# A change to a kernel

A Trainium2 kernel in raw Bass. Each change is traced through the code before it is run; then its result is given, and at the end why.

## The inputs

From the reference program:

~~~python
kernel_name = 'mk_macaron_d1_jaxref_r4_9d4e77'
~~~

The reference program's inputs, by name, type and shape:

~~~text
L0_attn_x: float32 [8, 512, 256]
L0_attn_weight: float32 [4096, 256]
L0_ffn_wqkv: float32 [2, 256, 1536]
L0_ffn_q_scale: float32 [2, 64]
L0_ffn_k_scale: float32 [2, 64]
L0_ffn_wo: float32 [2, 512, 256]
L0_ffn_ln_g: float32 [2, 256]
L0_ffn_ln_b: float32 [2, 256]
L0_ffn_w1: float32 [2, 256, 1364]
L0_ffn_b1: float32 [2, 1364]
L0_ffn_w2: float32 [2, 682, 256]
L0_ffn_b2: float32 [2, 256]
~~~

## The kernel

This version passes the check below. Parts that the changes do not touch are left out, as marked.

~~~python
from contextlib import ExitStack
import numpy as np
import concourse.bass as bass
from concourse import mybir
ALU = mybir.AluOpType
ACT = mybir.ActivationFunctionType
AX = mybir.AxisListType
F32 = mybir.dt.float32
F32R = mybir.dt.float32r
P = 128
B, N, D = 8, 512, 256
NT = N // P
KD = D // P
HEADS, DH = 8, 64
PAIRS = HEADS // 2
INNER = HEADS * DH
HID = int(D * 4 * 2 / 3)
FJ = HID // P
HR = HID - FJ * P
QK_SCALE = 8.0
EPS = 1e-5
LAYERS = 2
ROUNDS = LAYERS * B
GH = 16
GS = D // GH
# ... lines 26 to 32 left out
def rotary_tables():
    f = np.float32
    half = np.arange(0, DH, 2, dtype=f)
# ... lines 36 to 40 left out
    power = (t - f(N // 2)) / f(P // 2)
# ... lines 42 to 50 left out
def build(nc, ctx, x, g_w, wqkv, q_scale, k_scale, wo, ln_g, ln_b, w1, b1, w2, b2, tables, out):
    def sb(name, shape, dt=F32, c=ctx):
        return c.enter_context(nc.sbuf_tensor(name, shape, dt))
    def sem(name):
        return ctx.enter_context(nc.semaphore(name))
    def need(eng, s, value):
        if isinstance(value, int) and value <= 0:
            return
        eng.wait_ge(s, value)
    def need_apart(eng, *waits):
        for s, v in waits:
            need(eng, s, v)
            eng.sem_inc(S["apart"], 1)
    def f32(ap):
        return ap.bitcast(F32)
    stream = nc.dram_tensor("stream", (2 * ROUNDS, N, D), F32, kind="Internal").ap()
    x_mid = nc.dram_tensor("x_mid", (2, B, N, D), F32, kind="Internal").ap()
    def tokens(ap, row):
        if isinstance(row, int):
            return ap[row].rearrange("(t p) d -> p t d", p=P)
        return ap[bass.ds(row, 1)].rearrange("o (t p) d -> p (o t) d", p=P)
    ident = sb("ident", [P, P])
    mask = sb("mask", [P, 2 * P])
    minus_half = sb("minus_half", [P, 2 * HEADS])
# ... lines 75 to 78 left out
    wqkv_s = [sb(f"wqkv_{s}", [P, KD, 3 * INNER], F32R) for s in ("hi", "lo")]
    wo_s = [sb(f"wo_{s}", [P, PAIRS, D], F32R) for s in ("hi", "lo")]
    w1_s = [sb(f"w1_{s}", [P, KD, 2 * HID], F32R) for s in ("hi", "lo")]
    w2_s = [sb(f"w2_{s}", [P, FJ + 1, D], F32R) for s in ("hi", "lo")]
# ... lines 83 to 99 left out
    hT = [sb(f"hT_{s}", [P, KD, N], F32R, ffn_mem) for s in ("hi", "lo")]
    nT = [sb(f"nT_{s}", [P, KD, N], F32R, ffn_mem) for s in ("hi", "lo")]
    turned_qk = sb("turned_qk", [P, 2, 2, INNER], c=ffn_mem)
    m1 = [[turned_qk[:, w, r, :] for r in range(2)] for w in range(2)]
    qT = sb("qT", [P, PAIRS, N], c=ffn_mem)
    kT = sb("kT", [P, PAIRS, N], c=ffn_mem)
    v_s = [sb(f"v_{s}", [P, NT, PAIRS, 3 * DH], F32R, ffn_mem) for s in ("hi", "lo")]
    pT = [sb(f"pT_{s}", [P, 2, 7 * P], F32R, ffn_mem) for s in ("hi", "lo")]
    oT = [sb(f"oT_{s}", [P, 2, N], F32R, ffn_mem) for s in ("hi", "lo")]
    gate = sb("gate", [P, 2, N], c=ffn_mem)
    hid = sb("hid", [P, 2, N], c=ffn_mem)
    hid_r = sb("hid_r", [P, N], c=ffn_mem)
# ... lines 112 to 118 left out
    st = sb("st", [P, NT, 2, 6], c=ffn_mem)
    mv = sb("mv", [P, NT, 2], c=ffn_mem)
    ve = sb("ve", [P, NT], c=ffn_mem)
    rs = sb("rs", [P, NT], c=ffn_mem)
# ... lines 123 to 142 stand in the diff
    TB = [psum[:, 2, :], psum[:, 3, :]]
    AV = psum[:, 4, :]
    UB = psum[:, 5, :]
    ACC = [psum[:, 6, :], psum[:, 7, :]]
    names = """apart consts x0_in x0_stats x0_var x0_rs x0_z stage
        w_in0 w_in1 w_hi w_lo w_small rope_ok bias_mm bias_ok
        x_in x_stored shift_in xold_in
        pe_z pe_qkv pe_qk_t pe_s pe_p pe_av pe_wo pe_n pe_w1 pe_w2
        act_x act_z act_sq act_v act_qk act_exp act_p act_av act_n act_gate act_u
# ... lines 152 to 158 stand in the diff
        eng.drain().then_inc(S["stage"], 1)
        eng.wait_ge(S["stage"], 5 * (k + 1))
    block = ctx.enter_context(nc.Block())
    def rounds(eng, call, prep, a_round, w_a, w_f, last_f):
        n0 = call * ROUNDS
# ... lines 164 to 166 left out
        a_round(n0, f=None, final=False, nxt="first")
        a_round(n0 + 1, f=n0, final=False, nxt="loop0")
        with eng.Fori(n0 + 2, n0 + B) as n:
            a_round(n, f=n - 1, final=False, nxt="loop0")
        w_a(2 * call + 1)
        a_round(n0 + B, f=n0 + B - 1, final=False, nxt="loop1")
        w_f(2 * call + 1)
        with eng.Fori(n0 + B + 1, n0 + ROUNDS - 1) as n:
            a_round(n, f=n - 1, final=True, nxt="loop1")
        a_round(n0 + ROUNDS - 1, f=n0 + ROUNDS - 2, final=True, nxt=None)
        last_f(n0 + ROUNDS - 1)
# ... lines 178 to 182 left out
        return stage * (W_A + W_F) + (G_CHUNKS if stage >= 2 else 0)
    G_BASE = 2 * (W_A + W_F)
    CHUNK_DMAS = [1, 1, 1, 1, 1, 3] * 2 + [1] * G_CHUNKS + [1, 1, 1, 1, 1, 3] * 2
    def chunk_in(eng, k):
# ... lines 187 to 192 stand in the diff
            sp.dma_start(x_all[:, b * NT:(b + 1) * NT, :], tokens(x, b)).then_inc(S["x0_in"], 16)
        for b in range(B):
            sp.wait_ge(S["x0_z"], NT * (b + 1))
            sp.dma_start(tokens(stream, b), x_all[:, b * NT:(b + 1) * NT, :]).then_inc(S["x0_in"], 16)
        sp.wait_ge(S["x0_in"], 16 * 2 * B)
        stage_end(sp, 0)
        def chunk(k, dst_src):
            if k >= 2:
                sp.wait_ge(S["w_lo"], k - 1)
            for dst, src in dst_src:
                sp.dma_start(dst, src).then_inc(S[f"w_in{k % 2}"], 16)
        def w_a(stage):
            l, k = stage % LAYERS, w_base(stage)
            if stage:
                sp.wait_ge(S["pe_p"], 2 * HEADS * B * stage)
                sp.wait_ge(S["pe_s"], 2 * HEADS * B * stage)
            sp.dma_start(rope[:], tables).then_inc(S["w_small"], 16)
            for i, ap in enumerate((q_scale, k_scale)):
# ... lines 211 to 215 left out
        def w_f(stage):
            l, k = stage % LAYERS, w_base(stage) + W_A
            if stage % LAYERS:
                sp.wait_ge(S["pe_p"], 2 * HEADS * (B * stage + 1))
                sp.wait_ge(S["dve_w2"], 2 * B * stage)
# ... lines 221 to 223 left out
            for c in range(2):
                lo = HID * (1 - c)
# ... lines 226 to 235 left out
        def prep(n, stored):
# ... lines 237 to 239 left out
            need_apart(sp, *waits)
            sp.dma_start(xnext[:], tokens(stream, n)).then_inc(S["x_in"], 16)
        def f_part(m, final):
# ... lines 243 to 245 left out
            sp.dma_start(nrm[1:P, :, P:D], xmid[0:P - 1, :, P:D]).then_inc(S["shift_in"], 16)
            sp.dma_start(nrm[0:1, 1:NT, P:D], xmid[P - 1:P, 0:NT - 1, P:D]).then_inc(S["shift_in"], 16)
            return final
        def f_tail(m, final, call):
            if final:
                need_apart(sp, (S["pe_n"], KD * (m + 1)))
                before = x if call == 0 else x_mid[1]
                sp.dma_start(nrm[:], tokens(before, m - call * ROUNDS - B)).then_inc(S["xold_in"], 16)
            need_apart(sp, (S["dve_w2"], 2 * m + 2))
            if final:
                after = x_mid[0] if call == 0 else out
                sp.dma_start(tokens(after, m - call * ROUNDS - B), xmid[:]).then_inc(S["x_stored"], 16)
            else:
                sp.dma_start(tokens(stream, m + B), xmid[:]).then_inc(S["x_stored"], 16)
        for call in range(2):
            def a_round(n, f, final, nxt, call=call):
                if f is not None:
                    f_part(f, final)
                if nxt:
                    prep(n + 1, {"first": None, "loop0": 16 * (n - 1), "loop1": 16 * (n - 6)}[nxt])
                if f is not None:
# ... lines 267 to 270 left out
                sp.wait_ge(S["x_stored"], 16 * (m + 1))
                stage_end(sp, 1 + 2 * call)
            rounds(sp, call, prep, a_round, w_a, w_f, last_f)
            if call == 0:
# ... lines 275 to 287 stand in the diff
        nc.gpsimd.memset(ident[:], 0.0)
        nc.gpsimd.memset(mask[:], 0.0)
        nc.gpsimd.memset(half0[:], -0.5)
        nc.gpsimd.memset(minus_half[:], -0.5).then_inc(S["consts"], 1)
        pool.wait_ge(S["consts"], 1)
        nc.gpsimd.affine_select(out=ident[:], in_=ident[:], compare_op=ALU.not_equal, fill=1.0, base=0,
# ... lines 294 to 300 left out
        nc.gpsimd.tensor_tensor(rs0[:], ve0[:], half0[:], ALU.pow).then_inc(S["x0_rs"], 1)
# ... lines 302 to 308 left out
        def phase1(n, m):
            for step in PHASE1:
                kind, i = step[0], int(step[1])
                if kind == "k" and n is not None:
                    r = i % 2
                    pool.wait_ge(S["dve_rope"], 2 * (NT * n + i) + 1)
                    nc.gpsimd.tensor_tensor(m1[0][r], m1[0][r], m2[0][r], ALU.add).then_inc(S["pool_q"], 1)
                    pool.wait_ge(S["dve_rope"], 2 * (NT * n + i) + 2)
                    nc.gpsimd.tensor_tensor(m1[1][r], m1[1][r], m2[1][r], ALU.add).then_inc(S["pool_m"], 1)
# ... lines 318 to 324 left out
                    nc.gpsimd.tensor_tensor(kv, kv, rinv[:, i, HEADS:2 * HEADS].unsqueeze(2).to_broadcast([P, HEADS, DH]),
                                            ALU.mult).then_inc(S["pool_k"], 1)
                if m is None:
                    continue
                if kind == "v" and i == 0:
                    pool.wait_ge(S["dve_var"], m + 1)
                    nc.gpsimd.tensor_tensor(rs[:], ve[:], minus_half[:, 0:NT], ALU.pow).then_inc(S["pool_rs"], 1)
                if kind == "u":
                    hr, s = (hid[:, i % 2, :], P) if i < FJ else (hid_r[0:HR + 1, :], HR + 1)
                    pool.wait_ge(S["act_u"], (FJ + 1) * m + i + 1)
                    nc.gpsimd.tensor_tensor(pT[1][0:s, i % 2, 0:N], hr, f32(pT[0][0:s, i % 2, 0:N]), ALU.subtract
                                            ).then_inc(S["pool_u"], 1)
        def a_round(n, f, final, nxt):
            phase1(n, f)
            for h in range(HEADS):
                need_apart(pool, (S["dve_rz"], HEADS * n + h + 1))
                for i in range(NT):
                    a = P if i == 0 else 0
                    last = nc.gpsimd.tensor_scalar(probs[:, h % 3, i, a:], probs[:, h % 3, i, a:], rz[:, h, i:i + 1],
                                                   1.0, ALU.mult, ALU.mult)
                last.then_inc(S["pool_n"], 1)
        for call in range(2):
            def last_f(m, call=call):
                phase1(None, m)
# ... lines 349 to 367 stand in the diff
        copy = nc.scalar.copy
        stage_end(act, 0)
        def split_hi(k, outs):
            chunk_in(act, k)
            for o, i, scale in outs:
                if scale is None:
                    last = copy(o, i)
# ... lines 375 to 377 left out
        def w_a(stage):
            k = w_base(stage)
            need(act, S["pe_qkv"], 12 * B * stage)
            need(act, S["pe_wo"], PAIRS * B * stage)
            for kt in range(KD):
                split_hi(k + kt, [(wqkv_s[0][:, kt, :], WBUF[(k + kt) % 2], None)])
            split_hi(k + 2, [(wo_s[0][:].rearrange("p k d -> p (k d)"), WBUF[(k + 2) % 2][:, 0:PAIRS * D], None)])
# ... lines 385 to 395 left out
        def prep(n, stored):
            need(act, S["pe_qkv"], 12 * n)
            for half in range(KD):
                act.wait_ge(S["pe_z"], KD * n + half + 1)
                if half == 0:
                    copy(hT[0][:, 0, :], TB[0]).then_inc(S["act_z"], 1)
                else:
                    copy(hT[0][:, 1, 1:N], TB[1][:, 0:N - 1]).then_inc(S["act_z"], 1)
        def phase1(n, m):
            tb = 0
            for step in PHASE1:
                kind, i = step[0], int(step[1])
                if n is not None:
                    if kind == "q" and i == 0:
                        act.wait_ge(S["x_in"], 16 * (n + 1))
                        need(act, S["dve_wo"], 2 * n)
                        copy(xin[:], xnext[:]).then_inc(S["act_x"], 1)
# ... lines 413 to 425 left out
                    if kind in "QK":
# ... lines 427 to 429 left out
                        copy((qT, kT)[w][:, :, i * P:(i + 1) * P],
                             TB[(2 * i + w) % 2].rearrange("p (a q) -> p a q", a=PAIRS)).then_inc(S["act_qk"], 1)
                if m is not None:
                    if kind == "n":
                        need(act, S["pe_w1"], 12 * m)
                        for half in range(KD):
                            act.wait_ge(S["pe_n"], KD * m + half + 1)
                            copy(nT[0][:, half, :], TB[half]).then_inc(S["act_n"], 1)
# ... lines 438 to 444 left out
                    if kind == "u":
# ... lines 446 to 451 left out
                        copy(pT[0][0:s, i % 2, 0:N], hr).then_inc(S["act_u"], 1)
        def a_round(n, f, final, nxt):
            phase1(n, f)
            for s in range(SLOTS):
                if 0 <= s - 2 < HEADS:
                    h = s - 2
                    for half in range(2):
# ... lines 459 to 464 left out
                        copy(pT[0][:, h % 2, half * 4 * P:half * 4 * P + w], TB[half][:, 0:w]).then_inc(S["act_p"], 1)
                if s in AV_OUT:
# ... lines 467 to 470 left out
                    copy(oT[0][:, p % 2, :], AV).then_inc(S["act_av"], 1)
# ... lines 472 to 483 left out
        for call in range(2):
# ... lines 485 to 487 left out
            rounds(act, call, prep, a_round, w_a, w_f, last_f)
            if call == 0:
                for c in range(G_CHUNKS):
                    k = G_BASE + c
# ... lines 492 to 527 stand in the diff
        V = nc.vector
        for b in range(B):
            dve.wait_ge(S["x0_in"], 16 * B)
            for t in range(b * NT, (b + 1) * NT):
                V.bn_stats(st0[:, t, :], x_all[:, t, :]).then_inc(S["x0_stats"], 1)
        dve.wait_ge(S["x0_stats"], B * NT)
        for t in range(B * NT):
            V.bn_aggr(mv0[:, t, :], st0[:, t, :]).then_inc(S["x0_stats"], 1)
        dve.wait_ge(S["x0_stats"], 2 * B * NT)
        V.tensor_scalar(ve0[:], mv0[:, :, 1], EPS, None, ALU.add).then_inc(S["x0_var"], 1)
        dve.wait_ge(S["x0_rs"], 1)
        for t in range(B * NT):
            V.tensor_scalar(x_all[:, t, :], x_all[:, t, :], mv0[:, t, 0:1], rs0[:, t:t + 1], ALU.subtract, ALU.mult
                            ).then_inc(S["x0_z"], 1)
        stage_end(dve, 0)
        def split_lo(k, outs):
            dve.wait_ge(S["w_hi"], k + 1)
            for lo, hi, i, scale in outs:
# ... lines 546 to 590 left out
        def phase1(n, m, final):
            for step in PHASE1:
                kind, i = step[0], int(step[1])
                if n is not None:
                    if kind in "qk":
# ... lines 596 to 601 left out
                        src = RB[(3 * i + w) % 2]
# ... lines 603 to 610 left out
                    if kind == "v":
                        dve.wait_ge(S["act_v"], NT * n + i + 1)
                        v3 = [v[:, i].rearrange("p a (s d) -> p a s d", s=3)[:, :, ::2, :] for v in v_s]
                        V.tensor_tensor(v3[1], RB[(3 * i + 2) % 2].rearrange("p (a s d) -> p a s d", a=PAIRS, s=2),
                                        f32(v3[0]), ALU.subtract).then_inc(S["dve_v"], 1)
# ... lines 616 to 622 left out
                if m is not None:
                    if kind == "v" and i == 0:
                        need(dve, S["pe_n"], KD * m)
                        V.memset(nrm[0:1, 0, P:D], 0.0).then_inc(S["dve_st"], 1)
# ... lines 627 to 639 left out
                        V.tensor_scalar(ve[:], mv[:, :, 1], EPS, None, ALU.add).then_inc(S["dve_var"], 1)
# ... lines 641 to 653 left out
                    if kind == "a":
# ... lines 655 to 658 left out
                        V.scalar_tensor_tensor(hr, UB[0:s, :], b1t[0:s, 2 * i + 1:2 * i + 2], gate[0:s, i % 2, :],
                                               ALU.add, ALU.mult).then_inc(S["dve_hid"], 1)
                    if kind == "w" and i == FJ:
# ... lines 662 to 668 left out
                        if final:
                            dve.wait_ge(S["xold_in"], 16 * finals(m))
                            dve.wait_ge(S["dve_add"], 2 * finals(m))
                            for b in range(2):
                                xv = xmid[:, 2 * b:2 * b + 2, :].rearrange("p t d -> p (t d)")
                                V.scalar_tensor_tensor(xv, xv, 0.5, nrm[:, 2 * b:2 * b + 2, :].rearrange("p t d -> p (t d)"),
                                                       ALU.mult, ALU.add).then_inc(S["dve_w2"], 1)
        def a_round(n, f, final, nxt):
# ... lines 677 to 680 left out
            V.tensor_scalar(rq[:, 1], rinv[:, :, 0:HEADS], -QK_SCALE, None, ALU.mult).then_inc(S["dve_rq"], 1)
            for s in range(-1, SLOTS):
# ... lines 683 to 686 left out
                if 0 <= s - 2 < HEADS:
                    h = s - 2
                    for half in range(2):
                        dve.wait_ge(S["act_p"], 2 * (HEADS * n + h) + half + 1)
                        a, w = half * 4 * P, (4 - half) * P
                        V.tensor_tensor(pT[1][:, h % 2, a:a + w], TB[half][:, 0:w], f32(pT[0][:, h % 2, a:a + w]),
                                        ALU.subtract).then_inc(S["dve_p"], 1)
# ... lines 694 to 698 left out
                if s + 1 < HEADS:
                    h = s + 1
                    for half in range(2):
# ... lines 702 to 706 left out
                        need_apart(dve, *waits)
# ... lines 708 to 716 left out
                    V.tensor_tensor(nb[:, h, :], mx[:, h, :], rq[:, 1, :, h], ALU.mult).then_inc(S["dve_nb"], 1)
# ... lines 718 to 721 left out
            if f is not None:
                dve.wait_ge(S["x_stored"], 16 * n)
            for b in range(2):
                V.tensor_tensor(xmid[:, 2 * b:2 * b + 2, :].rearrange("p t d -> p (t d)"), ACC[b],
                                xin[:, 2 * b:2 * b + 2, :].rearrange("p t d -> p (t d)"), ALU.add
                                ).then_inc(S["dve_wo"], 1)
        for call in range(2):
            def finals(m, call=call):
                return m + 1 - B * (call + 1)
# ... lines 731 to 733 left out
            rounds(dve, call, prep, a_round, w_a, w_f, last_f)
            if call == 0:
                for c in range(G_CHUNKS):
                    k = G_BASE + c
# ... lines 738 to 809 stand in the diff
        mm, turn = nc.tensor.matmul, nc.tensor.transpose
        stage_end(pe, 0)
        def three(out_, lhs, rhs, start, stop, **kw):
            mm(out_, lhs[0], rhs[0], start=start, stop=False, **kw)
            mm(out_, lhs[1], rhs[0], start=False, stop=False, **kw)
            return mm(out_, lhs[0], rhs[1], start=False, stop=stop, **kw)
        def w_a(stage):
            weights_done(pe, w_base(stage) + W_A)
        def w_f(stage):
# ... lines 819 to 822 left out
            need(pe, S["dve_hid"], (FJ + 1) * B * stage)
            for j in range(FJ + 1):
                s = P if j < FJ else HR
                for c in range(2):
                    lo = HID * (1 - c) + j * P
# ... lines 828 to 841 left out
        def phase1(n, m):
            for step in PHASE1:
# ... lines 844 to 877 left out
                if m is not None:
# ... lines 879 to 885 left out
                    if kind in "ga":
# ... lines 887 to 894 left out
                        lo = HID * (1 - c) + i * P
# ... lines 896 to 910 left out
        def a_round(n, f, final, nxt):
            phase1(n, f)
            for s in range(-1, SLOTS):
# ... lines 914 to 950 left out
                if 0 <= s - 3 < HEADS:
# ... lines 952 to 958 left out
                    for j in range(NT):
                        w = 2 * P if j < NT - 1 else P
                        last = three(AV[:, j * P:j * P + w], [v[:, j, p, c:c + P] for v in v_s],
                                     [x_[:, h % 2, 2 * j * P:2 * j * P + w] for x_ in pT],
                                     h % 2 == 0 and j == 0, h % 2 == 1 and j == NT - 1, skip_group_check=True)
                    last.then_inc(S["pe_av"], 1)
                if s in AV_OUT:
                    p = AV_OUT.index(s)
                    pe.wait_ge(S["dve_av"], PAIRS * n + p + 1)
                    if p == 0 and f is not None:
                        pe.wait_ge(S["dve_w2"], 2 * (f + 1))
                    for t in range(NT):
                        last = three(ACC[t // 2][:, (t % 2) * D:(t % 2 + 1) * D],
                                     [o[:, p % 2, t * P:(t + 1) * P] for o in oT], [w_[:, p, :] for w_ in wo_s],
                                     p == 0 and t % 2 == 0, p == PAIRS - 1, skip_group_check=True)
                    last.then_inc(S["pe_wo"], 1)
        for call in range(2):
            def last_f(m, call=call):
                phase1(None, m)
                stage_end(pe, 1 + 2 * call)
# ... lines 979 to 1030 stand in the diff
def kernel(**inputs):
    import concourse.bacc as bacc
    from concourse.bass_utils import run_bass_kernel_spmd
    nc = bacc.Bacc("TRN2", target_bir_lowering=False, num_devices=1)
# ... lines 1035 to 1041 left out
    args.append(nc.dram_tensor("out", (B, N, D), F32, kind="ExternalOutput").ap())
# ... lines 1043 to 1045 left out
~~~

## The check

Each version is built for the chip and then run in the instruction-level simulator with its race detector on. The run must end, and the outputs must be finite and agree with the reference within bounds. A version can fail by a data race, a semaphore race, a deadlock, NaN or inf, wrong values, a read of memory that it has not written, or a refusal by the build. The simulator fills memory that was never written with NaN and refuses most reads of bytes that still belong to an earlier tile. The race detector takes semaphore waits and drains, with what follows from them, as order. Queue order serves between TensorE's matmuls and transposes, except in the row-tile case below; on another engine it does not order a compute instruction's write after an earlier compute instruction's read, whatever the distance. It also counts as data races, when nothing orders them, two engines on one PSUM bank and 32-partition quadrant, reads included; two matmuls from different row tiles of one tiling mode into one bank and quadrant; and two Pool instructions in which different Q7 cores both read or both write the same 16 partitions, the cores being counted from each operand's start partition. A wait on an engine's compute instruction covers its earlier compute instructions. Most reads of SBUF or PSUM bytes last written under another tensor's name are refused, padding included.

## Change 1, to the kernel above

~~~diff
--- before.py
+++ after.py
@@ -123,20 +123,24 @@
     ffn_mem.close()
     glb_mem = ExitStack()
     gw = [sb(f"gw_{s}", [P, GH * KD, D], F32R, glb_mem) for s in ("hi", "lo")]
-    gx = sb("gx", [P, NT, D], c=glb_mem)
-    gy = [sb(f"gy_{s}", [P, NT, D], F32R, glb_mem) for s in ("hi", "lo")]
+    gx = [sb(f"gx{r}", [P, NT, D], c=glb_mem) for r in range(2)]
+    flat_w1, flat_w2 = [[w_[:].rearrange("p k d -> p (k d)") for w_ in ws] for ws in (w1_s, w2_s)]
+    gy0 = [sb(f"gy_{s}", [P, NT, D], F32R, glb_mem)[:] for s in ("hi", "lo")]
+    gy = [gy0, [w_[:, 0:NT * D].rearrange("p (t d) -> p t d", d=D) for w_ in flat_w2]]
+    goT = [[w_[:, r * KD * N:(r + 1) * KD * N].rearrange("p (c n) -> p c n", n=N) for w_ in flat_w1]
+           for r in range(2)]
     ga = raw[:, 0:2 * NT * GH * GS].rearrange("p (s t h c g) -> p s t h c g", s=2, t=NT, h=GH // 4, c=4)
     gaT = sb("gaT", [P, 2, 2, N], F32R, glb_mem)
     ge = sb("ge", [P, 4, N], c=glb_mem)
     ges = [sb(f"ge_{s}", [P, 4, N], F32R, glb_mem) for s in ("hi", "lo")]
-    goT = [sb(f"goT_{s}", [P, KD, N], F32R, glb_mem) for s in ("hi", "lo")]
     gz = sb("gz", [P, GH, NT], c=glb_mem)
     grz = sb("grz", [P, GH, NT], c=glb_mem)
     gst = sb("gst", [P, NT, 6], c=glb_mem)
     gmv = sb("gmv", [P, NT, 2], c=glb_mem)
     gve = sb("gve", [P, NT], c=glb_mem)
     grs = sb("grs", [P, NT], c=glb_mem)
-    gn = ge[:, 0:2, :].rearrange("p a (b d) -> p (a b) d", d=D)
+    gn = sb("gn", [P, NT, D], c=glb_mem)
+    gout = sb("gout", [P, NT, D], c=glb_mem)
     glb_mem.close()
     psum = ctx.enter_context(nc.psum_tensor("psum", [P, 8, N], F32))
     RB = [psum[:, 0, :], psum[:, 1, :]]
@@ -152,7 +156,7 @@
         dve_z dve_rope dve_sum dve_ssq dve_v dve_rq dve_add dve_red dve_s dve_nb dve_rz dve_p dve_av dve_wo
         dve_st dve_mv dve_var dve_n dve_nlo dve_hid dve_w2
         pool_r pool_q pool_m pool_k pool_n pool_rs pool_u
-        g_in g_out g_st g_mv g_var g_rs g_y g_yhi g_ylo g_pack g_t g_tc g_s g_exp g_hi g_lo g_o g_ohi g_olo
+        g_in g_sum g_out g_st g_mv g_var g_rs g_y g_yhi g_ylo g_pack g_t g_tc g_s g_exp g_hi g_lo g_o g_ohi g_olo
         g_rz g_w g_acc g_st2 g_mv2 g_var2 g_rs2 g_z""".split()
     S = {n: sem(n) for n in names}
     def stage_end(eng, k):
@@ -187,6 +191,27 @@
         eng.wait_ge(S[f"w_in{k % 2}"], 16 * sum(CHUNK_DMAS[k % 2:k + 1:2]))
     def weights_done(eng, k):
         eng.wait_ge(S["w_lo"], k)
+    G_STEPS = GH * NT
+    def sequences(eng, body):
+        body(0, 0, "first")
+        with eng.Fori(0, B // 2 - 1) as pair:
+            body(2 * pair + 1, 1, "middle")
+            body(2 * pair + 2, 0, "middle")
+        body(B - 1, 1, "last")
+    def steps(which, tail):
+        return range(G_STEPS + (tail if which == "last" else 0))
+    def back(b, r, which, k, lag):
+        if k >= lag:
+            return (b, r, k - lag) if k - lag < G_STEPS else (None, None, None)
+        return (None, None, None) if which == "first" else (b - 1, 1 - r, k - lag + G_STEPS)
+    LAG_O = 2
+    LAG_W = LAG_O + NT
+    LAG_OUT = 5 - (NT - 1)
+    LAG_ADD = 11 - (NT - 1)
+    LAG_END = LAG_ADD + 1
+    TAIL = LAG_END + 4
+    NEXT_ST, NEXT_VAR, NEXT_POW, NEXT_N, NEXT_HI, NEXT_LO = 24, 26, 26, 28, 30, 32
+    END_ST, END_VAR, END_POW, END_N = LAG_END, LAG_END + 1, LAG_END + 1, LAG_END + 3
     @block.sync
     def _(sp):
         for b in range(B):
@@ -275,13 +300,23 @@
                 for c in range(G_CHUNKS):
                     chunk(G_BASE + c, [(WBUF[(G_BASE + c) % 2][:, 0:G_COLS * D].rearrange("p (k d) -> p k d", d=D),
                                         g_w[c * G_COLS * P:(c + 1) * G_COLS * P, :].rearrange("(k p) d -> p k d", p=P))])
-                with sp.Fori(0, B) as b:
-                    sp.dma_start(gx[:], tokens(x_mid[0], b)).then_inc(S["g_in"], 16)
+                for b in range(2):
+                    sp.dma_start(gx[b][:], tokens(x_mid[0], b)).then_inc(S["g_in"], 16)
+                def store(b, r):
                     need_apart(sp, (S["g_acc"], NT * GH * (b + 1)))
-                    sp.dma_start(tokens(x_mid[1], b), gx[:]).then_inc(S["g_out"], 16)
-                    need_apart(sp, (S["g_z"], NT * (b + 1)))
-                    sp.dma_start(tokens(stream, b + ROUNDS), gn[:]).then_inc(S["g_out"], 16)
-                    need_apart(sp, (S["g_out"], 32 * (b + 1)))
+                    sp.dma_start(tokens(x_mid[1], b), gx[r][:]).then_inc(S["g_sum"], 16)
+                    need_apart(sp, (S["g_z"], b + 1))
+                    sp.dma_start(tokens(stream, b + ROUNDS), gout[:]).then_inc(S["g_out"], 16)
+                def sequence(b, r, which):
+                    if which != "first":
+                        store(b - 1, 1 - r)
+                        if which != "last":
+                            need_apart(sp, (S["g_sum"], 16 * b))
+                            sp.dma_start(gx[1 - r][:], tokens(x_mid[0], b + 1)).then_inc(S["g_in"], 16)
+                sequences(sp, sequence)
+                store(B - 1, 1)
+                sp.wait_ge(S["g_sum"], 16 * B)
+                sp.wait_ge(S["g_out"], 16 * B)
                 stage_end(sp, 2)
     @block.gpsimd
     def _(pool):
@@ -349,19 +384,24 @@
                 stage_end(pool, 1 + 2 * call)
             rounds(pool, call, prep, a_round, w_a, w_f, last_f)
             if call == 0:
-                with pool.Fori(0, B) as b:
-                    pool.wait_ge(S["g_var"], b + 1)
-                    nc.gpsimd.tensor_tensor(grs[:], gve[:], minus_half[:, 0:NT], ALU.pow).then_inc(S["g_rs"], 1)
-                    for h in range(GH):
-                        for t in range(NT):
-                            k = h * NT + t
-                            pool.wait_ge(S["g_hi"], GH * NT * b + k + 1)
-                            if k >= 4:
-                                pool.wait_ge(S["g_o"], GH * NT * b + k - 3)
+                def power(s_in, s_out, b):
+                    pool.wait_ge(S[s_in], b + 1)
+                    nc.gpsimd.tensor_tensor(grs[:], gve[:], minus_half[:, 0:NT], ALU.pow).then_inc(S[s_out], 1)
+                def sequence(b, r, which):
+                    for k in steps(which, TAIL):
+                        if k < G_STEPS:
+                            pool.wait_ge(S["g_hi"], G_STEPS * b + k + 1)
+                            if which != "first" or k >= 4:
+                                pool.wait_ge(S["g_o"], KD * (G_STEPS * b + k - 3))
                             nc.gpsimd.tensor_tensor(ges[1][:, k % 4, :], ge[:, k % 4, :], f32(ges[0][:, k % 4, :]),
                                                     ALU.subtract).then_inc(S["g_lo"], 1)
-                    pool.wait_ge(S["g_var2"], b + 1)
-                    nc.gpsimd.tensor_tensor(grs[:], gve[:], minus_half[:, 0:NT], ALU.pow).then_inc(S["g_rs2"], 1)
+                        if k == NEXT_POW and which != "last":
+                            power("g_var", "g_rs", b + 1)
+                        c, _, kk = back(b, r, which, k, END_POW)
+                        if kk == G_STEPS - 1:
+                            power("g_var2", "g_rs2", c)
+                power("g_var", "g_rs", 0)
+                sequences(pool, sequence)
                 stage_end(pool, 2)
     @block.scalar
     def _(act):
@@ -492,36 +532,43 @@
                     split_hi(k, [(gw[0][:, c * G_COLS:(c + 1) * G_COLS, :].rearrange("p k d -> p (k d)"),
                                   WBUF[k % 2][:, 0:G_COLS * D], None)])
                 weights_done(act, G_BASE + G_CHUNKS)
-                with act.Fori(0, B) as b:
+                def y_hi(b, r):
                     act.wait_ge(S["g_y"], b + 1)
-                    copy(gy[0][:].rearrange("p t d -> p (t d)"), gn.rearrange("p t d -> p (t d)")).then_inc(S["g_yhi"], 1)
-                    def turned(pp):
-                        for side in range(2):
-                            act.wait_ge(S["g_t"], GH * b + 2 * pp + side + 1)
-                            if pp >= 2:
-                                act.wait_ge(S["g_s"], GH * NT * b + 8 * (pp - 1))
-                            copy(gaT[:, pp % 2, side, :], TB[side]).then_inc(S["g_tc"], 1)
-                    def out_hi(h):
-                        act.wait_ge(S["g_o"], NT * (GH * b + h) + NT)
-                        if h >= 1:
-                            act.wait_ge(S["g_w"], GH * b + h)
-                        for c in range(KD):
-                            copy(goT[0][:, c, :], psum[:, 4 + c, :]).then_inc(S["g_ohi"], 1)
-                    turned(0)
-                    for k in range(GH * NT + 2):
-                        if k % 8 == 2 and k // 8 + 1 < GH // 2:
-                            turned(k // 8 + 1)
-                        if k < GH * NT:
+                    need(act, S["g_o"], KD * G_STEPS * (b - 1))
+                    copy(gy[r][0].rearrange("p t d -> p (t d)"), gn[:].rearrange("p t d -> p (t d)")
+                         ).then_inc(S["g_yhi"], 1)
+                def turned(b, pp):
+                    for side in range(2):
+                        act.wait_ge(S["g_t"], GH * b + 2 * pp + side + 1)
+                        need(act, S["g_s"], G_STEPS * b + 8 * (pp - 1))
+                        copy(gaT[:, pp % 2, side, :], TB[side]).then_inc(S["g_tc"], 1)
+                def sequence(b, r, which):
+                    for k in steps(which, TAIL):
+                        if k % 8 == 2 and k < G_STEPS:
+                            pp = k // 8 + 1
+                            if pp < GH // 2:
+                                turned(b, pp)
+                            elif which != "last":
+                                turned(b + 1, 0)
+                        if k < G_STEPS:
                             h, t = k // NT, k % NT
-                            act.wait_ge(S["g_s"], GH * NT * b + k + 1)
-                            if k == 0:
-                                act.wait_ge(S["g_ylo"], b + 1)
-                            if k >= 4:
-                                act.wait_ge(S["g_lo"], GH * NT * b + k - 3)
+                            act.wait_ge(S["g_s"], G_STEPS * b + k + 1)
+                            if which != "first" or k >= 4:
+                                act.wait_ge(S["g_lo"], G_STEPS * b + k - 3)
                             nc.scalar.activation(ge[:, k % 4, :], RB[k % 2], ACT.Exp, scale=GSCALE,
                                                  accum_out=gz[:, h, t:t + 1]).then_inc(S["g_exp"], 1)
-                        if k >= 5 and (k - 5) % 4 == 0:
-                            out_hi((k - 5) // 4)
+                        c, _, kk = back(b, r, which, k, LAG_OUT)
+                        if kk is not None and kk % NT == NT - 1:
+                            h = kk // NT
+                            for half in range(KD):
+                                act.wait_ge(S["g_o"], KD * (NT * (GH * c + h) + NT - 1) + half + 1)
+                                need(act, S["g_w"], GH * c + h - 1)
+                                copy(goT[h % 2][0][:, half, :], psum[:, 4 + half, :]).then_inc(S["g_ohi"], 1)
+                        if k == NEXT_HI and which != "last":
+                            y_hi(b + 1, 1 - r)
+                y_hi(0, 0)
+                turned(0, 0)
+                sequences(act, sequence)
                 stage_end(act, 2)
     @block.vector
     def _(dve):
@@ -738,72 +785,95 @@
                     g2 = [g[:, c * G_COLS:(c + 1) * G_COLS, :].rearrange("p k d -> p (k d)") for g in gw]
                     split_lo(k, [(g2[1], g2[0], WBUF[k % 2][:, 0:G_COLS * D], None)])
                 dve.wait_ge(S["w_lo"], G_BASE + G_CHUNKS)
-                with dve.Fori(0, B) as b:
-                    def norm(src, sems, done):
-                        st_, mv_, var_, rs_ = sems
-                        for t in range(NT):
-                            last = V.bn_stats(gst[:, t, :], src[:, t, :])
-                        last.then_inc(S[st_], 1)
-                        need_apart(dve, (S[st_], b + 1))
-                        for t in range(NT):
-                            last = V.bn_aggr(gmv[:, t, :], gst[:, t, :])
-                        last.then_inc(S[mv_], 1)
-                        dve.wait_ge(S[mv_], b + 1)
-                        V.tensor_scalar(gve[:], gmv[:, :, 1], EPS, None, ALU.add).then_inc(S[var_], 1)
-                        dve.wait_ge(S[rs_], b + 1)
-                        for t in range(NT):
-                            last = V.tensor_scalar(gn[:, t, :], src[:, t, :], gmv[:, t, 0:1], grs[:, t:t + 1],
-                                                   ALU.subtract, ALU.mult)
-                            if done == "g_z":
-                                last.then_inc(S["g_z"], 1)
-                        if done != "g_z":
-                            last.then_inc(S[done], 1)
-                    dve.wait_ge(S["g_in"], 16 * (b + 1))
-                    norm(gx, ("g_st", "g_mv", "g_var", "g_rs"), "g_y")
+                def statistics(b, src, s_st, s_mv):
+                    for t in range(NT):
+                        last = V.bn_stats(gst[:, t, :], src[:, t, :])
+                    last.then_inc(S[s_st], 1)
+                    need_apart(dve, (S[s_st], b + 1))
+                    for t in range(NT):
+                        last = V.bn_aggr(gmv[:, t, :], gst[:, t, :])
+                    last.then_inc(S[s_mv], 1)
+                def variance(b, s_mv, s_var):
+                    dve.wait_ge(S[s_mv], b + 1)
+                    V.tensor_scalar(gve[:], gmv[:, :, 1], EPS, None, ALU.add).then_inc(S[s_var], 1)
+                def normalise(b, dst, src, s_rs, done):
+                    dve.wait_ge(S[s_rs], b + 1)
+                    for t in range(NT):
+                        last = V.tensor_scalar(dst[:, t, :], src[:, t, :], gmv[:, t, 0:1], grs[:, t:t + 1],
+                                               ALU.subtract, ALU.mult)
+                    last.then_inc(S[done], 1)
+                def y_lo(b, r):
                     dve.wait_ge(S["g_yhi"], b + 1)
-                    dve.wait_ge(S["g_y"], b + 1)
-                    V.tensor_tensor(gy[1][:].rearrange("p t d -> p (t d)"), gn.rearrange("p t d -> p (t d)"),
-                                    f32(gy[0][:].rearrange("p t d -> p (t d)")), ALU.subtract).then_inc(S["g_ylo"], 1)
+                    V.tensor_tensor(gy[r][1].rearrange("p t d -> p (t d)"), gn[:].rearrange("p t d -> p (t d)"),
+                                    f32(gy[r][0].rearrange("p t d -> p (t d)")), ALU.subtract).then_inc(S["g_ylo"], 1)
+                def pack(b, r, quarter):
                     dve.wait_ge(S["g_ylo"], b + 1)
-                    def add_head(h):
-                        dve.wait_ge(S["g_w"], GH * b + h + 1)
-                        dve.wait_ge(S["g_rz"], GH * b + h + 1)
-                        if h:
-                            dve.wait_ge(S["g_acc"], NT * (GH * b + h))
-                        for t in range(NT):
-                            V.scalar_tensor_tensor(gx[:, t, :], ACC[t // 2][:, (t % 2) * D:(t % 2 + 1) * D],
-                                                   grz[:, h, t:t + 1], gx[:, t, :], ALU.mult, ALU.add
-                                                   ).then_inc(S["g_acc"], 1)
-                    def pack(quarter):
-                        if quarter:
-                            dve.wait_ge(S["g_t"], GH * b + 4 * quarter)
-                        cols = slice(quarter * 4 * GS, (quarter + 1) * 4 * GS)
-                        for side, parts in enumerate(((0, 1, 0, 1), (0, 0, 1, 1))):
-                            for c, part in enumerate(parts):
-                                last = V.tensor_copy(ga[:, side, :, :, c, :],
-                                                     f32(gy[part][:, :, cols]).rearrange("p t (h g) -> p t h g", g=GS))
-                        last.then_inc(S["g_pack"], 1)
-                    pack(0)
-                    for k in range(GH * NT + 8):
-                        if k < GH * NT:
-                            dve.wait_ge(S["g_exp"], GH * NT * b + k + 1)
-                            if k >= 4:
-                                dve.wait_ge(S["g_o"], GH * NT * b + k - 3)
+                    need(dve, S["g_t"], GH * b + 4 * quarter)
+                    cols = slice(quarter * 4 * GS, (quarter + 1) * 4 * GS)
+                    for side, parts in enumerate(((0, 1, 0, 1), (0, 0, 1, 1))):
+                        for c, part in enumerate(parts):
+                            last = V.tensor_copy(ga[:, side, :, :, c, :],
+                                                 f32(gy[r][part][:, :, cols]).rearrange("p t (h g) -> p t h g", g=GS))
+                    last.then_inc(S["g_pack"], 1)
+                def sequence(b, r, which):
+                    for k in steps(which, TAIL):
+                        if k < G_STEPS:
+                            dve.wait_ge(S["g_exp"], G_STEPS * b + k + 1)
+                            if which != "first" or k >= 4:
+                                dve.wait_ge(S["g_o"], KD * (G_STEPS * b + k - 3))
                             V.tensor_copy(ges[0][:, k % 4, :], ge[:, k % 4, :]).then_inc(S["g_hi"], 1)
-                        if k % 16 == 4 and k // 16 < 3:
-                            pack(k // 16 + 1)
-                        if k >= 5 and (k - 5) % 4 == 0 and (k - 5) // 4 < GH:
-                            h = (k - 5) // 4
+                        if k % 16 == 4 and k < G_STEPS:
+                            quarter = k // 16 + 1
+                            if quarter < 4:
+                                pack(b, r, quarter)
+                            elif which != "last":
+                                pack(b + 1, 1 - r, 0)
+                        c, _, kk = back(b, r, which, k, LAG_OUT)
+                        if kk is not None and kk % NT == NT - 1:
+                            h = kk // NT
                             V.reciprocal(grz[:, h, :], gz[:, h, :]).then_inc(S["g_rz"], 1)
-                            for c in range(KD):
-                                dve.wait_ge(S["g_ohi"], KD * (GH * b + h) + c + 1)
-                                V.tensor_tensor(goT[1][:, c, :], psum[:, 4 + c, :], f32(goT[0][:, c, :]), ALU.subtract
-                                                ).then_inc(S["g_olo"], 1)
-                        if k >= 11 and (k - 11) % 4 == 0 and (k - 11) // 4 < GH:
-                            h = (k - 11) // 4
-                            add_head(h)
-                    dve.wait_ge(S["g_acc"], GH * NT * (b + 1))
-                    norm(gx, ("g_st2", "g_mv2", "g_var2", "g_rs2"), "g_z")
+                            for half in range(KD):
+                                dve.wait_ge(S["g_ohi"], KD * (GH * c + h) + half + 1)
+                                V.tensor_tensor(goT[h % 2][1][:, half, :], psum[:, 4 + half, :],
+                                                f32(goT[h % 2][0][:, half, :]), ALU.subtract).then_inc(S["g_olo"], 1)
+                        c, q, kk = back(b, r, which, k, LAG_ADD)
+                        if kk is not None and kk % NT == NT - 1:
+                            h = kk // NT
+                            dve.wait_ge(S["g_w"], GH * c + h + 1)
+                            dve.wait_ge(S["g_rz"], GH * c + h + 1)
+                            need(dve, S["g_acc"], NT * (GH * c + h))
+                            for t in range(NT):
+                                V.scalar_tensor_tensor(gx[q][:, t, :], ACC[t // 2][:, (t % 2) * D:(t % 2 + 1) * D],
+                                                       grz[:, h, t:t + 1], gx[q][:, t, :], ALU.mult, ALU.add
+                                                       ).then_inc(S["g_acc"], 1)
+                        c, q, kk = back(b, r, which, k, END_ST)
+                        if kk == G_STEPS - 1:
+                            dve.wait_ge(S["g_acc"], NT * GH * (c + 1))
+                            statistics(c, gx[q], "g_st2", "g_mv2")
+                        c, q, kk = back(b, r, which, k, END_VAR)
+                        if kk == G_STEPS - 1:
+                            variance(c, "g_mv2", "g_var2")
+                        c, q, kk = back(b, r, which, k, END_N)
+                        if kk == G_STEPS - 1:
+                            need(dve, S["g_out"], 16 * c)
+                            normalise(c, gout, gx[q], "g_rs2", "g_z")
+                        if which != "last":
+                            if k == NEXT_ST:
+                                dve.wait_ge(S["g_in"], 16 * (b + 2))
+                                statistics(b + 1, gx[1 - r], "g_st", "g_mv")
+                            if k == NEXT_VAR:
+                                variance(b + 1, "g_mv", "g_var")
+                            if k == NEXT_N:
+                                normalise(b + 1, gn, gx[1 - r], "g_rs", "g_y")
+                            if k == NEXT_LO:
+                                y_lo(b + 1, 1 - r)
+                dve.wait_ge(S["g_in"], 16 * 2)
+                statistics(0, gx[0], "g_st", "g_mv")
+                variance(0, "g_mv", "g_var")
+                normalise(0, gn, gx[0], "g_rs", "g_y")
+                y_lo(0, 0)
+                pack(0, 0, 0)
+                sequences(dve, sequence)
                 stage_end(dve, 2)
     @block.tensor
     def _(pe):
@@ -979,52 +1049,55 @@
             rounds(pe, call, prep, a_round, w_a, w_f, last_f)
             if call == 0:
                 weights_done(pe, G_BASE + G_CHUNKS)
-                with pe.Fori(0, B) as b:
-                    def turn_pair(pp):
-                        pe.wait_ge(S["g_pack"], 4 * b + pp // 2 + 1)
-                        for side in range(2):
-                            if pp:
-                                pe.wait_ge(S["g_tc"], GH * b + 2 * (pp - 1) + side + 1)
-                            for t in range(NT):
-                                last = turn(TB[side][:, t * P:(t + 1) * P],
-                                            ga[:, side, t, 2 * (pp % 2):2 * (pp % 2) + 2].rearrange("p h c g -> p (h c g)"),
-                                            ident[:])
-                            last.then_inc(S["g_t"], 1)
-                    def project(h):
-                        pe.wait_ge(S["g_olo"], KD * (GH * b + h) + 2)
-                        if h:
-                            pe.wait_ge(S["g_acc"], NT * (GH * b + h))
+                def turn_pair(b, pp):
+                    pe.wait_ge(S["g_pack"], 4 * b + pp // 2 + 1)
+                    for side in range(2):
+                        need(pe, S["g_tc"], GH * b + 2 * (pp - 1) + side + 1)
                         for t in range(NT):
-                            for c in range(KD):
-                                last = three(ACC[t // 2][:, (t % 2) * D:(t % 2 + 1) * D],
-                                             [o[:, c, t * P:(t + 1) * P] for o in goT], [g[:, h * KD + c, :] for g in gw],
-                                             t % 2 == 0 and c == 0, c == KD - 1, skip_group_check=True)
-                        last.then_inc(S["g_w"], 1)
-                    turn_pair(0)
-                    for k in range(GH * NT + 2):
-                        if k % 8 == 1 and k // 8 + 1 < GH // 2:
-                            turn_pair(k // 8 + 1)
-                        if k < GH * NT:
+                            last = turn(TB[side][:, t * P:(t + 1) * P],
+                                        ga[:, side, t, 2 * (pp % 2):2 * (pp % 2) + 2].rearrange("p h c g -> p (h c g)"),
+                                        ident[:])
+                        last.then_inc(S["g_t"], 1)
+                def sequence(b, r, which):
+                    for k in steps(which, TAIL):
+                        if k % 8 == 1 and k < G_STEPS:
+                            pp = k // 8 + 1
+                            if pp < GH // 2:
+                                turn_pair(b, pp)
+                            elif which != "last":
+                                turn_pair(b + 1, 0)
+                        if k < G_STEPS:
                             h, t = k // NT, k % NT
                             rows = slice((h % 2) * 4 * GS, (h % 2 + 1) * 4 * GS)
                             if k % 8 == 0:
                                 pe.wait_ge(S["g_tc"], GH * b + 2 * (h // 2) + 2)
-                            if k >= 2:
-                                pe.wait_ge(S["g_exp"], GH * NT * b + k - 1)
+                            if which != "first" or k >= 2:
+                                pe.wait_ge(S["g_exp"], G_STEPS * b + k - 1)
                             mm(RB[k % 2], gaT[rows, (h // 2) % 2, 0, t * P:(t + 1) * P], gaT[rows, (h // 2) % 2, 1, :],
                                start=True, stop=True).then_inc(S["g_s"], 1)
-                        if k >= 2:
-                            h, t = (k - 2) // NT, (k - 2) % NT
-                            pe.wait_ge(S["g_lo"], GH * NT * b + k - 1)
-                            if t == 0 and h:
-                                need(pe, S["g_olo"], KD * (GH * b + h))
-                            for c in range(KD):
-                                last = three(psum[:, 4 + c, :], [y[:, t, c * P:(c + 1) * P] for y in gy],
-                                             [e[:, (k - 2) % 4, :] for e in ges], t == 0, t == NT - 1)
-                            last.then_inc(S["g_o"], 1)
-                            if t == NT - 1 and h:
-                                project(h - 1)
-                    project(GH - 1)
+                        c, q, kk = back(b, r, which, k, LAG_O)
+                        if kk is not None:
+                            h, t = kk // NT, kk % NT
+                            pe.wait_ge(S["g_lo"], G_STEPS * c + kk + 1)
+                            for half in range(KD):
+                                if t == 0:
+                                    need(pe, S["g_olo"], KD * (GH * c + h - 1) + half + 1)
+                                three(psum[:, 4 + half, :], [y[:, t, half * P:(half + 1) * P] for y in gy[q]],
+                                      [e[:, kk % 4, :] for e in ges], t == 0, t == NT - 1).then_inc(S["g_o"], 1)
+                        c, _, kk = back(b, r, which, k, LAG_W)
+                        if kk is not None and kk % NT == NT - 1:
+                            h = kk // NT
+                            need(pe, S["g_acc"], NT * (GH * c + h))
+                            for half in range(KD):
+                                pe.wait_ge(S["g_olo"], KD * (GH * c + h) + half + 1)
+                                for t in range(NT):
+                                    last = three(ACC[t // 2][:, (t % 2) * D:(t % 2 + 1) * D],
+                                                 [o[:, half, t * P:(t + 1) * P] for o in goT[h % 2]],
+                                                 [g[:, h * KD + half, :] for g in gw],
+                                                 t % 2 == 0 and half == 0, half == KD - 1, skip_group_check=True)
+                            last.then_inc(S["g_w"], 1)
+                turn_pair(0, 0)
+                sequences(pe, sequence)
                 stage_end(pe, 2)
 INPUTS = ["L0_attn_x", "L0_attn_weight", "L0_ffn_wqkv", "L0_ffn_q_scale", "L0_ffn_k_scale", "L0_ffn_wo",
           "L0_ffn_ln_g", "L0_ffn_ln_b", "L0_ffn_w1", "L0_ffn_b1", "L0_ffn_w2", "L0_ffn_b2"]
~~~

### Trace

1. Hunks in order.
   - Buffers: `gx` becomes two tensors. `gy[1]` is a view of `w2_s` and `goT` two slots in `w1_s`; `gn` and `gout` are new; the `goT` tensor goes.
   - Semaphore list: `g_sum` is added.
   - Helpers: `sequences` (0, then pairs 1..6, then 7), `back` and the lag constants.
   - SP: double-buffered loads, with stores one sequence late.
   - Pool: `power` and lags; `g_o` now counts by KD.
   - ACT: `y_hi`, `turned`, alternating `goT` slot (banks 2..5).
   - DVE: norms, packs and adds move to steps inside neighbouring sequences.
   - PE: pair 0 of the next sequence is turned early; `project` moves to lag 6 with `half` outermost (banks 6, 7).

2. Shapes. HID = 682, so flat `w1_s` has 2*1364 = 2728 columns and `goT` takes 2*1024 = 2048. Flat `w2_s` has 6*256 = 1536, and `gy[1]` takes 1024. Both fit and are F32R, and the views only split the free dimension, so partitions stay in dim 0.

3. Are live weights destroyed? Call 0 ends in `stage_end(pe, 1 + 2 * call)`, a drain plus a five-engine barrier. `CHUNK_DMAS` lists both weight sets again after the G chunks, so call 1 reloads them. The first `w_f` call of `rounds` is left out. Names stay `w1_s`/`w2_s` on both sides, and columns 1024.. of `w2_s` are untouched.

4. Space per partition. The new group is gw 64, gx 8, gy 8, gaT 8, ge 8, ges 16, gn 4, gout 4 KiB, plus about 0.7: near 120.7, against 116.7 before. Permanent printed tensors are about 66.8 KiB. `raw`, `WBUF` and others are in left-out lines, so no total can be formed. Growth is 4 KiB and remains an open risk.

5. Loop arithmetic. `Fori(0, 3)` gives b = 1..6 with r = 1, 0, 1, 0, 1, 0; the last is b = 7, r = 1. `back` at k < lag gives b-1, 1-r, kk = k-lag+64. LAG_O 2, LAG_W 6, LAG_OUT 2, LAG_ADD 8, LAG_END 9, TAIL 13. The last sequence runs to k = 76; its END_N falls at 63+12 = 75, inside. No task is lost.

6. `ges` slots. Writers at step k wait for `KD * (G_STEPS * b + k - 3)`. PE increments twice per step, so this means step k-4 is complete in both halves. At b = 1, k = 0 it is 122 = 2*61, sequence 0 steps 0..60, and slot 0 was last read at step 60. `ge` is freed by `g_lo` 64b+k-3 on the same slot arithmetic. Scores wait `g_exp` 64b+k-1, freeing RB[k%2], which also orders row tiles 0 and 64 in one bank.

7. Banks 4 and 5. For head h, half, PE waits `g_olo` `KD * (GH * c + h - 1) + half + 1`: exactly that half of the previous head. DVE's subtraction waited `g_ohi`, so both readers are done. ACT waits `KD*(4h'+3)+half+1`, with h' = GH*c+h: for h' = 0, half 0 this is 7, and PE's order is six increments for t = 0..2, then the first half. Can PE write bank 5 while ACT reads bank 4? Yes, and those are different banks.

8. `goT` slots. ACT's write waits `g_w` GH*c+h-1, so head h-2 is projected; that covers PE reads and, through `g_olo`, DVE's read. At c = b, h = 0, slot 0 was used by head 14 of b-1, and the wait is 16b-1, which includes head 14. DVE's low half follows through `g_ohi`.

9. Banks 6 and 7. With `half` outermost, t = 0, half 0 starts and clears bank 6. Then t = 1 finds clear bits and overwrites; half 1 adds to both. By the Trainium skill's PSUM page, `first_mm` clears the bank's bits, not its data, so one start per bank is right for disjoint columns. Bank 7 is the same from t = 2. PE waits `g_acc` 4(16c+h), so previous adds have read the bank.

10. `ga` and `gaT`. `pack(b+1, 1-r, 0)` at k = 52 waits `g_t` 16(b+1), all pairs turned; the last is turned at PE step 49. PE turns the next pair 0 at k = 57, waiting `g_tc` 16b+15+side, pair 7 copied out. ACT at 58 waits `g_s` 64b+56, which frees slot 0 of pair 6. Pair 1 at k = 2 waits 64b, freeing slot 1.

11. `gy` and `gn`. `y_hi(b+1)` at k = 30 waits `g_o` 128b, so sequence b-1, which last used that half, is finished. DVE's old packs are covered by `g_y`. The low write follows `g_yhi`. `gn` is rewritten at k = 28 after `y_lo` reads; `pack` waited `g_ylo` at 52 of the previous sequence, closing the same-engine write after read.

12. Shared `gst`, `gmv`, `gve`, `grs`. Ends of b-1 fall at k = 8, 9, 9, 11, the next norm at 24, 26, 26, 28. Does `bn_aggr` at 24 overtake normalise at 11? DVE's wait for exp 24 implies `g_lo` of step 20, hence DVE's copy 20, which covers step 11. The k = 8 statistics are covered likewise against step 28 of the sequence before. Pool rewrites `grs` only after a variance issued after the reader. `grz` is likewise far apart, through `g_exp`.

13. `gx` and DMA. Two first loads share `g_in`, but the first wait is for 32, both. Load 2 is issued after `g_acc` 64 and `g_z` 1, and DVE passed 32 before that. For b = 1, DVE waits 48 at k = 24. Load 3 is issued only after the adds of sequence 1 end in sequence 2, so no later increment can meet 48. Overwriting gx[0] follows `g_sum` 16 and `g_z` 1, hence after the store and the normalise read.

14. `gout` and `g_out`. DVE waits 16c, and store c is issued after `g_z` c+1, which is after that wait. At pair 0, c = 0 is an expression, so `need` emits a wait for 0, met at once. `g_sum` increments alternate with their waits; the final two are summed to 128.

15. Cycles. Head h: PE output at 4h+5, ACT and DVE copies 4h+5, projection 4h+9, add 4h+11. Projection needs add h-1 at DVE 4h+7, and that needs projection h-1 at PE 4h+5. At a boundary, head 15 projects at PE step 5, adds at DVE 7, and head 0 projects at 9. Norm steps: DVE 9, Pool 9, DVE 11; DVE 26, Pool 26, DVE 28, ACT 30, DVE 32. DVE 24 needs SP's load, released by `g_z` at DVE 11. Each points backwards, or to an earlier place in one step.

16. Weighing. No ordering or value fault was found. The riskiest new access is the reload of `gx[1 - r]`, closed by `need_apart(sp, (S["g_sum"], 16 * b))` together with the preceding `g_z` wait in `store`. The remaining doubts are the 4 KiB of growth with hidden tensors and the left-out reload of `w1_s`/`w2_s`. The forecast is a pass, with a build refusal for space as the chief alternative.

Verdict before the run: it passes the check (chance of passing: 80 in 100).

### Result

The version passed the check.

## Why change 1 passed

A near version failed with a semaphore race:

~~~text
SemaphoreRace: DVE (I-13787) waits for semaphore $170 g_out >= 224, which can be met by SP (I-377) (incremented it to 208), SP (I-380) (incremented it to 224) and also by SP (I-380) (incremented it to 224), SP (I-383) (incremented it to 240): on hardware the wait may pass after either.
~~~

From that version to this one:

~~~diff
--- before.py
+++ after.py
@@ -157,5 +157,5 @@
         dve_st dve_mv dve_var dve_n dve_nlo dve_hid dve_w2
         pool_r pool_q pool_m pool_k pool_n pool_rs pool_u
-        g_in g_out g_st g_mv g_var g_rs g_y g_yhi g_ylo g_pack g_t g_tc g_s g_exp g_hi g_lo g_o g_ohi g_olo
+        g_in g_sum g_out g_st g_mv g_var g_rs g_y g_yhi g_ylo g_pack g_t g_tc g_s g_exp g_hi g_lo g_o g_ohi g_olo
         g_rz g_w g_acc g_st2 g_mv2 g_var2 g_rs2 g_z""".split()
     S = {n: sem(n) for n in names}
@@ -305,5 +305,5 @@
                 def store(b, r):
                     need_apart(sp, (S["g_acc"], NT * GH * (b + 1)))
-                    sp.dma_start(tokens(x_mid[1], b), gx[r][:]).then_inc(S["g_out"], 16)
+                    sp.dma_start(tokens(x_mid[1], b), gx[r][:]).then_inc(S["g_sum"], 16)
                     need_apart(sp, (S["g_z"], b + 1))
                     sp.dma_start(tokens(stream, b + ROUNDS), gout[:]).then_inc(S["g_out"], 16)
@@ -312,9 +312,10 @@
                         store(b - 1, 1 - r)
                         if which != "last":
-                            need_apart(sp, (S["g_out"], 32 * b))
+                            need_apart(sp, (S["g_sum"], 16 * b))
                             sp.dma_start(gx[1 - r][:], tokens(x_mid[0], b + 1)).then_inc(S["g_in"], 16)
                 sequences(sp, sequence)
                 store(B - 1, 1)
-                sp.wait_ge(S["g_out"], 32 * B)
+                sp.wait_ge(S["g_sum"], 16 * B)
+                sp.wait_ge(S["g_out"], 16 * B)
                 stage_end(sp, 2)
     @block.gpsimd
@@ -855,5 +856,5 @@
                         c, q, kk = back(b, r, which, k, END_N)
                         if kk == G_STEPS - 1:
-                            need(dve, S["g_out"], 32 * c)
+                            need(dve, S["g_out"], 16 * c)
                             normalise(c, gout, gx[q], "g_rs2", "g_z")
                         if which != "last":
~~~

The place most likely to break is the pair of output stores on SP. Both DMAs of a sequence can be in flight while DVE waits to reuse `gout`.

In the near version both stores incremented `g_out`, and DVE waited for `32 * c`. In the middle sequences `need_apart(sp, (S["g_out"], 32 * b))` kept the next pair of stores back. The last sequence skips that wait, so `store(B - 1, 1)` issues its `x_mid` store after `g_acc` 512 alone. Sequence 6's stores may still be pending. DVE's wait for 32*7 = 224 can then be met by I-377 with I-380, or by I-380 with I-383, as the message says. I-383 is likely that final `x_mid` store.

The passing version gives the `x_mid` store its own `g_sum`. Only stream stores raise `g_out`, and DVE waits for `16 * c`. Stream store c is issued after `need_apart(sp, (S["g_z"], b + 1))` with b = c, which DVE raises only after that wait. No later increment can help meet it. The DMA page of the Trainium skill states the rule: two DMAs in flight on one semaphore can fill each other's count. On a chip, DVE could overwrite `gout` while the stream store of sequence 6 still reads it (not run).

The trace in hindsight. The forecast was right. Step 14 decided it: "store c is issued after `g_z` c+1, which is after that wait" keeps later `g_out` increments away from 16c, and the same step checks that `g_sum` ends at 128. Step 4 left the space total open and step 3 the reload of `w1_s` and `w2_s`, both resting on left-out lines; the pass settles that the build has room and that the values agree with the reference. Step 16 named the `gx` reload as the riskiest access, while the near version failed on the `g_out` wait of step 14.

To carry over. When DMA stores are left in flight across iterations, check for each semaphore they share that every increment an earlier wait did not count is ordered after that wait or after the increments that the wait counted. Check the last iteration separately, where a reload and its wait are skipped.
